# Pacing of the embedding gathers on the GpSimd queue, with a scratch buffer and a semaphore of its own

A Trainium2 kernel in raw Bass, reviewed for correctness before it was run.

## The reference

~~~python
import numpy as np
import jax
import jax.numpy as jnp
def _softmax(x, axis=-1):
    return jax.nn.softmax(x, axis=axis)
def _gelu(x):
    return jax.nn.gelu(x, approximate=True)
def _silu(x):
    return jax.nn.silu(x)
def _sigmoid(x):
    return jax.nn.sigmoid(x)
def _layernorm(x, axis=-1, eps=1e-05):
    m = jnp.mean(x, axis=axis, keepdims=True)
    v = jnp.var(x, axis=axis, keepdims=True)
    return (x - m) / jnp.sqrt(v + eps)
def _scatter_add(tgt, idx, src, axis=0):
    return tgt.at[idx].add(src)
def _segment_sum(src, seg, n):
    return jax.ops.segment_sum(src, seg, n)
kernel_name = 'mk_dlrm_tower_d1_rec_r8_90793b'
def setup_inputs(seed: int=0):
    np.random.seed(seed)
    _w = jnp.asarray
    def _rec_inputs():
        import jax
        import jax.numpy as jnp
        _tk = jax.random.key(seed)
        dense_ctx = jax.random.normal(jax.random.fold_in(_tk, 190), (1024, 16), jnp.float32)
        ids = jnp.stack([jax.random.randint(jax.random.fold_in(_tk, 200 + f), (1024,), 0, v, jnp.int32) for f, v in enumerate([1250, 12500, 12500, 1250, 125000, 1250, 1000, 12500, 12500, 1250, 12500, 1250, 125000, 125000, 1000, 1000, 12500, 1000, 12500, 1000, 12500, 1000, 1250, 1000, 1250, 1250, 1000, 1000, 1250, 1000, 1000, 1000])], axis=1)
        tbl_0 = 0.05 * jax.random.normal(jax.random.fold_in(_tk, 500 + 0), (1250, 64), jnp.float32)
        tbl_1 = 0.05 * jax.random.normal(jax.random.fold_in(_tk, 500 + 1), (12500, 64), jnp.float32)
        tbl_2 = 0.05 * jax.random.normal(jax.random.fold_in(_tk, 500 + 2), (12500, 64), jnp.float32)
        tbl_3 = 0.05 * jax.random.normal(jax.random.fold_in(_tk, 500 + 3), (1250, 64), jnp.float32)
        tbl_4 = 0.05 * jax.random.normal(jax.random.fold_in(_tk, 500 + 4), (125000, 64), jnp.float32)
        tbl_5 = 0.05 * jax.random.normal(jax.random.fold_in(_tk, 500 + 5), (1250, 64), jnp.float32)
        tbl_6 = 0.05 * jax.random.normal(jax.random.fold_in(_tk, 500 + 6), (1000, 64), jnp.float32)
        tbl_7 = 0.05 * jax.random.normal(jax.random.fold_in(_tk, 500 + 7), (12500, 64), jnp.float32)
        tbl_8 = 0.05 * jax.random.normal(jax.random.fold_in(_tk, 500 + 8), (12500, 64), jnp.float32)
        tbl_9 = 0.05 * jax.random.normal(jax.random.fold_in(_tk, 500 + 9), (1250, 64), jnp.float32)
        tbl_10 = 0.05 * jax.random.normal(jax.random.fold_in(_tk, 500 + 10), (12500, 64), jnp.float32)
        tbl_11 = 0.05 * jax.random.normal(jax.random.fold_in(_tk, 500 + 11), (1250, 64), jnp.float32)
        tbl_12 = 0.05 * jax.random.normal(jax.random.fold_in(_tk, 500 + 12), (125000, 64), jnp.float32)
        tbl_13 = 0.05 * jax.random.normal(jax.random.fold_in(_tk, 500 + 13), (125000, 64), jnp.float32)
        tbl_14 = 0.05 * jax.random.normal(jax.random.fold_in(_tk, 500 + 14), (1000, 64), jnp.float32)
        tbl_15 = 0.05 * jax.random.normal(jax.random.fold_in(_tk, 500 + 15), (1000, 64), jnp.float32)
        tbl_16 = 0.05 * jax.random.normal(jax.random.fold_in(_tk, 500 + 16), (12500, 64), jnp.float32)
        tbl_17 = 0.05 * jax.random.normal(jax.random.fold_in(_tk, 500 + 17), (1000, 64), jnp.float32)
        tbl_18 = 0.05 * jax.random.normal(jax.random.fold_in(_tk, 500 + 18), (12500, 64), jnp.float32)
        tbl_19 = 0.05 * jax.random.normal(jax.random.fold_in(_tk, 500 + 19), (1000, 64), jnp.float32)
        tbl_20 = 0.05 * jax.random.normal(jax.random.fold_in(_tk, 500 + 20), (12500, 64), jnp.float32)
        tbl_21 = 0.05 * jax.random.normal(jax.random.fold_in(_tk, 500 + 21), (1000, 64), jnp.float32)
        tbl_22 = 0.05 * jax.random.normal(jax.random.fold_in(_tk, 500 + 22), (1250, 64), jnp.float32)
        tbl_23 = 0.05 * jax.random.normal(jax.random.fold_in(_tk, 500 + 23), (1000, 64), jnp.float32)
        tbl_24 = 0.05 * jax.random.normal(jax.random.fold_in(_tk, 500 + 24), (1250, 64), jnp.float32)
        tbl_25 = 0.05 * jax.random.normal(jax.random.fold_in(_tk, 500 + 25), (1250, 64), jnp.float32)
        tbl_26 = 0.05 * jax.random.normal(jax.random.fold_in(_tk, 500 + 26), (1000, 64), jnp.float32)
        tbl_27 = 0.05 * jax.random.normal(jax.random.fold_in(_tk, 500 + 27), (1000, 64), jnp.float32)
        tbl_28 = 0.05 * jax.random.normal(jax.random.fold_in(_tk, 500 + 28), (1250, 64), jnp.float32)
        tbl_29 = 0.05 * jax.random.normal(jax.random.fold_in(_tk, 500 + 29), (1000, 64), jnp.float32)
        tbl_30 = 0.05 * jax.random.normal(jax.random.fold_in(_tk, 500 + 30), (1000, 64), jnp.float32)
        tbl_31 = 0.05 * jax.random.normal(jax.random.fold_in(_tk, 500 + 31), (1000, 64), jnp.float32)
        _rk = jax.random.fold_in(_tk, 7)
        W_top1 = 0.0441942 * jax.random.normal(jax.random.fold_in(_tk, 801), (512, 512), jnp.float32)
        W_top2 = 0.0441942 * jax.random.normal(jax.random.fold_in(_tk, 802), (512, 256), jnp.float32)
        W_top3 = 0.0625 * jax.random.normal(jax.random.fold_in(_tk, 803), (256, 1), jnp.float32)
        b_top1 = jnp.zeros((512,), jnp.float32)
        b_top2 = jnp.zeros((256,), jnp.float32)
        return (dense_ctx, ids, tbl_0, tbl_1, tbl_2, tbl_3, tbl_4, tbl_5, tbl_6, tbl_7, tbl_8, tbl_9, tbl_10, tbl_11, tbl_12, tbl_13, tbl_14, tbl_15, tbl_16, tbl_17, tbl_18, tbl_19, tbl_20, tbl_21, tbl_22, tbl_23, tbl_24, tbl_25, tbl_26, tbl_27, tbl_28, tbl_29, tbl_30, tbl_31, W_top1, b_top1, W_top2, b_top2, W_top3)
    dense_ctx, ids, tbl_0, tbl_1, tbl_2, tbl_3, tbl_4, tbl_5, tbl_6, tbl_7, tbl_8, tbl_9, tbl_10, tbl_11, tbl_12, tbl_13, tbl_14, tbl_15, tbl_16, tbl_17, tbl_18, tbl_19, tbl_20, tbl_21, tbl_22, tbl_23, tbl_24, tbl_25, tbl_26, tbl_27, tbl_28, tbl_29, tbl_30, tbl_31, W_top1, b_top1, W_top2, b_top2, W_top3 = _rec_inputs()
    def _L0_rec_setup():
        import jax, jax.numpy as jnp
        import numpy as np
        BATCH = 256
        NUM_FIELDS = 32
        EMBED = 64
        NPAIRS = NUM_FIELDS * (NUM_FIELDS - 1) // 2
        ROW, COL = np.triu_indices(NUM_FIELDS, k=1)
        ROW = jnp.asarray(ROW)
        COL = jnp.asarray(COL)
        key = jax.random.key(seed)
        k1, k2 = jax.random.split(key)
        emb_inputs = jax.random.normal(k1, (BATCH, NUM_FIELDS, EMBED), dtype=jnp.float32)
        fan_in = NPAIRS * EMBED
        fan_out = EMBED * EMBED
        std = float(np.sqrt(2.0 / (fan_in + fan_out)))
        kernel = jax.random.normal(k2, (EMBED, NPAIRS, EMBED), dtype=jnp.float32) * std
        return {'emb_inputs': emb_inputs, 'kernel': kernel}
    _L0_rec_all = _L0_rec_setup()
    _L0_rec_in = {k: v for k, v in _L0_rec_all.items() if k in ('kernel',)}
    del _L0_rec_all
    return {'dense_ctx': dense_ctx, 'ids': ids, 'tbl_0': tbl_0, 'tbl_1': tbl_1, 'tbl_2': tbl_2, 'tbl_3': tbl_3, 'tbl_4': tbl_4, 'tbl_5': tbl_5, 'tbl_6': tbl_6, 'tbl_7': tbl_7, 'tbl_8': tbl_8, 'tbl_9': tbl_9, 'tbl_10': tbl_10, 'tbl_11': tbl_11, 'tbl_12': tbl_12, 'tbl_13': tbl_13, 'tbl_14': tbl_14, 'tbl_15': tbl_15, 'tbl_16': tbl_16, 'tbl_17': tbl_17, 'tbl_18': tbl_18, 'tbl_19': tbl_19, 'tbl_20': tbl_20, 'tbl_21': tbl_21, 'tbl_22': tbl_22, 'tbl_23': tbl_23, 'tbl_24': tbl_24, 'tbl_25': tbl_25, 'tbl_26': tbl_26, 'tbl_27': tbl_27, 'tbl_28': tbl_28, 'tbl_29': tbl_29, 'tbl_30': tbl_30, 'tbl_31': tbl_31, 'W_top1': W_top1, 'b_top1': b_top1, 'W_top2': W_top2, 'b_top2': b_top2, 'W_top3': W_top3, 'L0_rec_kernel': _L0_rec_in['kernel']}
def reference(dense_ctx, ids, tbl_0, tbl_1, tbl_2, tbl_3, tbl_4, tbl_5, tbl_6, tbl_7, tbl_8, tbl_9, tbl_10, tbl_11, tbl_12, tbl_13, tbl_14, tbl_15, tbl_16, tbl_17, tbl_18, tbl_19, tbl_20, tbl_21, tbl_22, tbl_23, tbl_24, tbl_25, tbl_26, tbl_27, tbl_28, tbl_29, tbl_30, tbl_31, W_top1, b_top1, W_top2, b_top2, W_top3, L0_rec_kernel):
    import jax
    import jax.numpy as jnp
    def _L0_rec_ref(emb_inputs, kernel):
        import jax, jax.numpy as jnp
        import numpy as np
        BATCH = 256
        NUM_FIELDS = 32
        EMBED = 64
        NPAIRS = NUM_FIELDS * (NUM_FIELDS - 1) // 2
        ROW, COL = np.triu_indices(NUM_FIELDS, k=1)
        ROW = jnp.asarray(ROW)
        COL = jnp.asarray(COL)
        p = emb_inputs[:, ROW]
        q = emb_inputs[:, COL]
        kp = jnp.einsum('bpj,ipj->bpi', p, kernel)
        outputs = jnp.sum(kp * q, axis=-1)
        return outputs[:, None, :]
    e = jnp.stack([tbl_0[ids[:, 0]], tbl_1[ids[:, 1]], tbl_2[ids[:, 2]], tbl_3[ids[:, 3]], tbl_4[ids[:, 4]], tbl_5[ids[:, 5]], tbl_6[ids[:, 6]], tbl_7[ids[:, 7]], tbl_8[ids[:, 8]], tbl_9[ids[:, 9]], tbl_10[ids[:, 10]], tbl_11[ids[:, 11]], tbl_12[ids[:, 12]], tbl_13[ids[:, 13]], tbl_14[ids[:, 14]], tbl_15[ids[:, 15]], tbl_16[ids[:, 16]], tbl_17[ids[:, 17]], tbl_18[ids[:, 18]], tbl_19[ids[:, 19]], tbl_20[ids[:, 20]], tbl_21[ids[:, 21]], tbl_22[ids[:, 22]], tbl_23[ids[:, 23]], tbl_24[ids[:, 24]], tbl_25[ids[:, 25]], tbl_26[ids[:, 26]], tbl_27[ids[:, 27]], tbl_28[ids[:, 28]], tbl_29[ids[:, 29]], tbl_30[ids[:, 30]], tbl_31[ids[:, 31]]], axis=1)
    z = _L0_rec_ref(e, L0_rec_kernel)
    z = z.reshape(z.shape[0], -1)
    h = jnp.concatenate([z, dense_ctx], axis=1)
    h = jnp.maximum(h @ W_top1 + b_top1, 0.0)
    h = jnp.maximum(h @ W_top2 + b_top2, 0.0)
    y = h @ W_top3
    return y
_drawn_inputs = setup_inputs
def setup_inputs(seed=0):
    import zlib
    import numpy as np
    out = dict(_drawn_inputs(seed))
    spreads = {'b_top1': (0.0, 0.1), 'b_top2': (0.0, 0.1)}
    factors = {'tbl_0': 8.0,
     'tbl_1': 8.0,
     'tbl_2': 8.0,
     'tbl_3': 8.0,
     'tbl_4': 8.0,
     'tbl_5': 8.0,
     'tbl_6': 8.0,
     'tbl_7': 8.0,
     'tbl_8': 8.0,
     'tbl_9': 8.0,
     'tbl_10': 8.0,
     'tbl_11': 8.0,
     'tbl_12': 8.0,
     'tbl_13': 8.0,
     'tbl_14': 8.0,
     'tbl_15': 8.0,
     'tbl_16': 8.0,
     'tbl_17': 8.0,
     'tbl_18': 8.0,
     'tbl_19': 8.0,
     'tbl_20': 8.0,
     'tbl_21': 8.0,
     'tbl_22': 8.0,
     'tbl_23': 8.0,
     'tbl_24': 8.0,
     'tbl_25': 8.0,
     'tbl_26': 8.0,
     'tbl_27': 8.0,
     'tbl_28': 8.0,
     'tbl_29': 8.0,
     'tbl_30': 8.0,
     'tbl_31': 8.0,
     'L0_rec_kernel': 8.0}
    for name, (base, spread) in spreads.items():
        noise = np.random.default_rng([zlib.crc32(name.encode()), seed]).standard_normal(out[name].shape)
        drawn = base * np.exp(spread * noise) if base else spread * noise
        out[name] = jnp.asarray(drawn.astype(out[name].dtype))
    for name, factor in factors.items():
        out[name] = (out[name] * factor).astype(out[name].dtype)
    return out
~~~

## The kernel before

This version passed the check below.

~~~python
import numpy as np
import concourse.bass as bass
from concourse import mybir
from contextlib import ExitStack
BATCH, FIELDS, EMBED, DENSE = 1024, 32, 64, 16
PAIRS = FIELDS * (FIELDS - 1) // 2
HID1, HID2 = 512, 256
P = 128
TILES = FIELDS // 2
SIZE = 256
BLOCKS = BATCH // SIZE
SUBS = SIZE // P
K_ORDER = []
for tile in range(TILES):
    K_ORDER += [((tile, s), (tile, s + 1)) for s in range(0, tile - 1, 2)]
    if tile % 4 == 3:
        K_ORDER.append(((tile - 2, tile - 3), (tile, tile - 1)))
    if tile % 8 == 7:
        K_ORDER.append((tile, None))
NK = len(K_ORDER)
IN_PASSES = [((tile, 0), (tile, 1)) for tile in range(2, TILES)]
DOUBLES = [double for double in K_ORDER if double not in IN_PASSES]
ND = len(DOUBLES)
QUADS = ND // 2
SLOTS = 16
ZGROUPS, ZROWS = 2, 4
NP = len(IN_PASSES) // 2 * SUBS
SUMS = 16
assert NK == 62 and ND == 48 and QUADS == 24 and NP == 14 and len(IN_PASSES) * 8 + DENSE == P
def k_of(d):
    return K_ORDER.index(DOUBLES[d])
def self_tile(tile, bank, half, side):
    return tile - 7 + 4 * side + 2 * bank + half
def z_row(d, bank, half, side):
    q, first = divmod(d, 2)
    column_tile = 32 * (2 * first + bank)
    return (side, column_tile + 2 * q + half) if q < SLOTS else (2, column_tile + 16 * side + 2 * (q - SLOTS) + half)
def pass_row(tile, bank, field):
    return 8 * (tile - 2) + 4 * bank + field
def tile_of(d):
    return DOUBLES[d][0] if DOUBLES[d][1] is None else DOUBLES[d][1][0]
def pass_of(j):
    return 2 + 2 * (j // SUBS), j % SUBS
URING, PRING, CRING, RING, LANES = 3, 8, 3, 8, 8
BURST = 4
def quads_behind(n):
    return range(max(0, n // 2 - 3), n // 2 - 1) if n % BURST == BURST - 1 else range(0)
LOOKED_UP = BLOCKS * TILES
SMALL, CHUNKS = 1000, 8
PART = SMALL // CHUNKS
BY_VECTOR = 6
BY_SCALAR = CHUNKS - BY_VECTOR
SPLIT = ((0, 112), (112, PART))
FIELD_AT = list(range(FIELDS))
for here, there in ((4, 14), (5, 15), (7, 17), (8, 19), (9, 21)):
    FIELD_AT[here], FIELD_AT[there] = there, here
FRONT = (2, 3, 0, 1, 4)
BY_PRODUCT = tuple(m for m, tile in enumerate(FRONT) if tile >= 2)
PRODUCTS, FIRST_SMALL = len(BY_PRODUCT), 4
def tile_at(m):
    b, tile = divmod(m, TILES)
    return b, FRONT[tile] if b == 0 and tile < len(FRONT) else tile
IN_Z_PS = BY_PRODUCT[1:]
def copied_first(m):
    return max([n + 1 for n in range(m) if (n in IN_Z_PS) == (m in IN_Z_PS)], default=0) if m < len(FRONT) else m
def rows_needed(b, tile):
    return b * TILES + max(FRONT.index(t) if b == 0 and t in FRONT else t for t in range(tile + 1)) + 1
def lane_count(m):
    return 32 * SUBS * (m // LANES + (m % LANES not in BY_PRODUCT))
AHEAD = 30
def pieces_in_front(m):
    return max(0, (4 * m - AHEAD) * (ND + NP) // (4 * TILES))
K_FIRST = [min(d for d, double in enumerate(K_ORDER) if (double[1] or double)[0] == tile) for tile in range(2, TILES)] + [NK]
K_AFTER_TILE = [max(0, tile - 3) for tile in range(2, TILES)]
START, GATHER, LANDING = 3.2, 1.25, 2.35
PIECE, QUAD, TURN, TRANSPOSE, COPY, FOLD, FILL, PRODUCT, COMPARE = 0.87, 0.87, 0.17, 0.33, 0.55, 0.5, 0.23, 3.5, 3.8
class Plan:
    def __init__(self):
        self.order, self.before, self.behind, self.quads, self.sums, self.folded = [], [], [], [], [], []
        self.fill = [0] * LOOKED_UP
        self.now, self.copied, self.issued, self.there, self.done, self.here = 5.6, 0, START, [], [], []
        self.open, self.passes, self.summed, self.folds, self.doubles, self.through, self.marks = [], 0, [], 0, 0, [0], [(0, 0, 0)]
        while self.doubles < BLOCKS * ND:
            self.step()
        while self.open:
            self.add_sums(SUMS, 0)
    def landed(self, m):
        while len(self.there) <= m:
            n = len(self.there)
            if n in BY_PRODUCT:
                self.there.append(6.0 + COMPARE * (tile_at(n)[1] - 1) - PRODUCT)
                continue
            self.issued = max(self.issued, self.done[n - RING] if n >= RING else 0, self.through[pieces_in_front(n)]) + 2 * SUBS * GATHER
            self.there.append(self.issued - GATHER + LANDING)
        return self.there[m]
    def count(self):
        m = len(self.done)
        return 2 if m >= TILES and m % 2 == 0 else 1
    def next_there(self):
        return self.landed(len(self.done) + self.count() - 1)
    def left(self):
        n = self.doubles
        while n < BLOCKS * ND and rows_needed(n // ND, tile_of(n % ND)) <= len(self.done):
            n += 1
        return n - self.doubles
    def pass_there(self):
        b, j = divmod(self.passes, NP)
        return b < BLOCKS and len(self.open) < CRING and rows_needed(b, pass_of(j)[0] + 1) <= len(self.done)
    def transpose(self, into):
        m, count = len(self.done), self.count()
        if self.next_there() > self.now:
            if m < len(FRONT) and m not in BY_PRODUCT:
                self.fill[m] = int(0.8 * (self.next_there() - self.now) / FILL)
            self.now = self.next_there()
        into.append((m, count))
        if m in BY_PRODUCT:
            self.now = max(self.now + PRODUCT, 6.0 + COMPARE * (tile_at(m)[1] - 1))
        else:
            self.now += TURN + TRANSPOSE * count
        self.done += [self.now] * count
        self.copied = self.now + COPY
    def step(self):
        left, more = self.left(), len(self.done) < LOOKED_UP
        if more and (left == 0 or left == 1 and len(self.done) < TILES):
            if self.next_there() > self.now and self.pass_there():
                self.add_pass()
                return
            self.transpose(self.here)
            if left == 0:
                if self.left() and self.pass_there():
                    self.add_pass()
                if len(self.done) < TILES or not self.left():
                    return
        self.add_double()
    def append(self, what):
        self.order.append(what)
        self.before.append(self.here)
        self.here = []
        self.behind.append([])
        self.quads.append(range(0))
        self.sums.append([])
        self.folded.append(None)
        self.now += PIECE
        self.through.append(self.now + PIECE)
        self.mark()
        self.add_sums(6 if len(self.open) == CRING or self.doubles >= (BLOCKS - 1) * ND else 4, 2)
    def mark(self, quads=0):
        self.marks.append((self.now, len(self.order), quads or self.marks[-1][2]))
    def in_front(self, m, part):
        first, last = (next(mark[0] for mark in self.marks if mark[1] == n * (ND + NP)) for n in (1, BLOCKS))
        due = first + (last - first) / (4 * (LOOKED_UP - TILES)) * (4 * (m - TILES) - AHEAD + part)
        return max(mark for mark in self.marks if mark[0] <= max(0, due))
    def add_double(self):
        n = self.doubles
        b, d = divmod(n, ND)
        if self.left() and rows_needed(b, tile_of(d)) == len(self.done):
            self.now = max(self.now, self.copied)
        self.append((b, d, None))
        self.doubles += 1
        if n % BURST == BURST - 1:
            if self.pass_there():
                self.add_pass()
            if self.pass_there() and len(self.open) < 2:
                self.add_pass()
            if len(self.done) < LOOKED_UP and self.next_there() <= self.now - 1.5:
                self.transpose(self.behind[-1])
            self.quads[-1] = quads_behind(n)
            self.now += TURN
            for quad in self.quads[-1]:
                self.now += QUAD
                self.mark(quad + 1)
            self.now += TURN
            if self.summed and len(self.order) > self.summed[0] + 3:
                self.summed.pop(0)
                self.folded[-1] = self.folds
                self.folds += 1
                self.now += FOLD
    def add_pass(self):
        b, j = divmod(self.passes, NP)
        self.append((b, None, j))
        self.open.append([len(self.order) - 1, b, j, 0])
        self.passes += 1
    def add_sums(self, count, distance):
        while count > 0 and self.open and self.open[0][0] <= len(self.order) - 1 - distance:
            n, b, j, first = self.open[0]
            end = min(SUMS, first + count)
            count -= end - first
            self.sums[-1].append((b, j, first, end))
            self.open[0][3] = end
            if end == SUMS:
                self.open.pop(0)
                if j == NP - 1:
                    self.summed.append(len(self.order))
PLAN = Plan()
AT = {what: n for n, what in enumerate(PLAN.order)}
PIECES = len(PLAN.order)
SELFS = [(b, d) for b, d, _ in PLAN.order if d is not None and DOUBLES[d][1] is None]
assert PIECES == len(AT) == BLOCKS * (ND + NP) and PLAN.folds == BLOCKS
def tower(nc, ids, first_ids, tables, kern, dense, w1, b1, w2, b2, w3, out):
    f32, f32r, u32 = mybir.dt.float32, mybir.dt.float32r, mybir.dt.uint32
    ALU, ACT = mybir.AluOpType, mybir.ActivationFunctionType
    with ExitStack() as ctx:
        def sb(name, shape, dt=f32):
            return ctx.enter_context(nc.sbuf_tensor(name, shape, dt))
        def pb(name, shape):
            return ctx.enter_context(nc.psum_tensor(name, shape, f32))
        def sem(name):
            return ctx.enter_context(nc.semaphore(name))
        k_sb = sb("k_sb", [P, NK, 2, P])
        rows = sb("rows", [P, TILES, BATCH])
        nat = sb("nat", [P, RING, SUBS, P])
        nat01 = sb("nat01", [P, 2, SUBS, 2, P])
        prod = sb("prod", [P, PRING, 2, 2, SIZE])
        with nc.sbuf_tensor("id_row", [1, 2 * SIZE * PRODUCTS], f32r) as id_row, nc.sbuf_tensor("one_row", [1, PART], f32r) as one_row:
            pass
        pass_prod = sb("pass_prod", [P, CRING, 2, 2, SIZE])
        z_nat = sb("z_nat", [P, 2, SUBS, P])
        zT = sb("zT", [P, ZROWS, BATCH])
        by_self = sb("by_self", [P, 2, 2, SIZE])
        w3_sb = sb("w3_sb", [P, HID2 // P])
        b1_sb = sb("b1_sb", [P, HID1 // P])
        b2_sb = sb("b2_sb", [P, HID2 // P])
        y_sb = sb("y_sb", [P, BATCH // 4])
        ids_sb = sb("ids_sb", [P, BATCH // P * FIELDS], u32)
        ident = sb("ident", [P, P])
        row_number = sb("row_number", [P, CHUNKS])
        sel = sb("sel", [P, 62])
        w1_sb, w2_sb = rows[:, :, 0:P], rows[:, 0:HID1 * HID2 // P // P, P:2 * P]
        def cols_of(b):
            return slice(b * SIZE, (b + 1) * SIZE)
        k_flat = k_sb.rearrange("p d s n -> p (d s n)")
        small = [rows[0:PART, n, 2 * SIZE:] for n in range(4)]
        ones = [rows[0:PART, 4 + n, 2 * SIZE:] for n in range(12)] + [zT[0:PART, n, 2 * SIZE:] for n in range(4)]
        for t in range(2, PRODUCTS):
            spare = k_flat[0:PART, (NK - 20 * (t - 1)) * 2 * P:(NK - 20 * (t - 2)) * 2 * P].rearrange("p (x n) -> p x n", n=2 * SIZE)
            small += [spare[:, CHUNKS + h] for h in range(2)]
            ones += [spare[:, c] for c in range(CHUNKS)]
        small = [table.rearrange("p (c n) -> p c n", c=CHUNKS) for table in small]
        one_line = prod.rearrange("p r b s n -> p (r b s n)")[0:1]
        small_ids = one_line[:, 0:2 * SIZE * PRODUCTS].bitcast(u32)
        id_numbers = prod.rearrange("p r b s n -> p (r b s n)")[0:PART, 20 * SIZE:20 * SIZE + 2 * SIZE * PRODUCTS].rearrange("p (t n) -> p t n", t=PRODUCTS)
        one_line = one_line[:, 8 * SIZE:8 * SIZE + PART]
        def h1T(g, cols):
            return k_flat[:, g * BATCH + cols.start:g * BATCH + cols.stop]
        def h2T(g, cols):
            return k_flat[:, (4 + g) * BATCH + cols.start:(4 + g) * BATCH + cols.stop]
        u_ps = pb("u_ps", [P, URING, 2, 2, SIZE])
        t_ps = pb("t_ps", [P, 2, SUBS, P])
        z_ps = pb("z_ps", [P, 2, SIZE])
        id_ps = [u_ps[0:PART, URING - 1, n].rearrange("p h n -> p (h n)") for n in range(2)]
        u_flat = u_ps.rearrange("p r h s n -> p (r h) (s n)")
        def h_ps(n):
            return u_flat[:, n % 6, :]
        ids_in, ident_zero, ident_ready = sem("ids_in"), sem("ident_zero"), sem("ident_ready")
        row_number_ready, ones_ready = sem("row_number_ready"), sem("ones_ready")
        distance_ready, ones_by_act = sem("distance_ready"), sem("ones_by_act")
        small_ids_in, small_table_in = sem("small_ids_in"), [sem(f"small_table_in{t}") for t in range(PRODUCTS)]
        one_line_ready, one_row_ready, ids_copied, id_row_ready, ids_spread = sem("one_line_ready"), sem("one_row_ready"), sem("ids_copied"), sem("id_row_ready"), sem("ids_spread")
        sel_zero, sel_ready = sem("sel_zero"), sem("sel_ready")
        gathered = [sem(f"gathered{s}") for s in range(LANES)]
        transposed, rows_ready, by_self_in = sem("transposed"), sem("rows_ready"), sem("by_self_in")
        k_in = [sem(f"k_in{n}") for n in range(TILES)]
        u_ready, prod_ready, summed, z_out = sem("u_ready"), sem("prod_ready"), sem("summed"), sem("z_out")
        z_zero, pass_summed, z_transposed, zT_out = sem("z_zero"), sem("pass_summed"), sem("z_transposed"), sem("zT_out")
        dense_in = [sem(f"dense_in{b}") for b in range(BLOCKS)]
        w1_in, w2_in, small_in = sem("w1_in"), sem("w2_in"), sem("small_in")
        h1_ps_ready, h1_ready, h2_ps_ready, h2_ready = sem("h1_ps_ready"), sem("h1_ready"), sem("h2_ps_ready"), sem("h2_ready")
        y_ps_ready, y_ready, stored = sem("y_ps_ready"), sem("y_ready"), sem("stored")
        def nat_of(m, s):
            b, tile = tile_at(m)
            return nat01[:, b % 2, s, tile, :] if tile < 2 else nat[:, m % RING, s, :]
        block_done = [max(AT[b, ND - 1, None], AT[b, None, NP - 1]) + 1 for b in range(BLOCKS)]
        block = ctx.enter_context(nc.Block())
        @block.gpsimd
        def _(pool):
            nc.gpsimd.memset(ident[:], 0.0).then_inc(ident_zero, 1)
            pool.wait_ge(ident_zero, 1)
            nc.gpsimd.affine_select(out=ident[:], in_=ident[:], compare_op=ALU.not_equal, fill=1.0, base=0,
                                    pattern=[[-1, P]], channel_multiplier=1).then_inc(ident_ready, 1)
            nc.gpsimd.iota(row_number[:], [[1, CHUNKS]], base=0, channel_multiplier=CHUNKS,
                           allow_small_or_imprecise_dtypes=True).then_inc(row_number_ready, 1)
            pool.wait_ge(ids_in, 16)
            for m in range(LOOKED_UP):
                if m in BY_PRODUCT:
                    continue
                b, tile = tile_at(m)
                if m >= LANES:
                    pool.wait_ge(transposed, m - LANES + 1)
                if tile == 0 and b >= 2:
                    pool.wait_ge(prod_ready, AT[b - 2, None, NP - 1] + 1)
                for n in range(SUBS):
                    for h in range(2):
                        _, pieces, quads = PLAN.in_front(m, 2 * n + h)
                        if pieces:
                            pool.wait_ge(u_ready, pieces)
                        if quads:
                            pool.wait_ge(summed, quads)
                        f = 2 * tile + h
                        col = (b * SUBS + n) * FIELDS + f
                        pool.indirect_dma_start(
                            nat_of(m, n)[:, h * EMBED:(h + 1) * EMBED], None, tables[f],
                            bass.IndirectOffsetOnAxis(ids_sb[:, col:col + 1], 0)).then_inc(gathered[m % LANES], 16)
            for m in range(LOOKED_UP - LANES, LOOKED_UP):
                pool.wait_ge(gathered[m % LANES], lane_count(m))
        @block.sync
        def _(sp):
            sp.dma_start(ids_sb[:], ids).then_inc(ids_in, 16)
            sp.dma_start(small_ids, first_ids).then_inc(small_ids_in, 16)
            def small_load(t):
                for h in range(2):
                    table = tables[FIRST_SMALL + 2 * t + h].rearrange("(p c) n -> p c n", c=CHUNKS)
                    for first, end in SPLIT:
                        sp.dma_start(small[2 * t + h][first:end], table[first:end]).then_inc(small_table_in[t], 16)
            for t in range(PRODUCTS):
                small_load(t)
            def by_self_load(n):
                b, d = SELFS[n]
                tile = DOUBLES[d][0]
                sp.wait_ge(rows_ready, b * TILES + tile + 1)
                if n > 0:
                    sp.wait_ge(prod_ready, AT[SELFS[n - 1] + (None,)] + 1)
                for bank in range(2):
                    for half in range(2):
                        t = self_tile(tile, bank, half, 0)
                        sp.dma_start(by_self[EMBED * half:EMBED * (half + 1), :, bank, :],
                                     rows[EMBED * (1 - bank):EMBED * (2 - bank), t:t + 5:4, cols_of(b)]).then_inc(by_self_in, 16)
            def dense_load(b):
                sp.dma_start(z_nat[:, b % 2, :, P - DENSE:P], dense[:, b * SUBS:(b + 1) * SUBS, :]).then_inc(dense_in[b], 16)
            for n, (first, end) in enumerate(zip(K_FIRST, K_FIRST[1:])):
                if K_AFTER_TILE[n] == 8:
                    by_self_load(0)
                if n == 0:
                    sp.wait_ge(gathered[FRONT.index(0)], lane_count(FRONT.index(0)))
                if K_AFTER_TILE[n]:
                    sp.wait_ge(transposed, K_AFTER_TILE[n])
                sp.dma_start(k_sb[:, first:end], kern[:, first:end]).then_inc(k_in[n + 2], 16)
            sp.dma_start(w3_sb[:], w3).then_inc(small_in, 16)
            sp.dma_start(b1_sb[:], b1).then_inc(small_in, 16)
            sp.dma_start(b2_sb[:], b2).then_inc(small_in, 16)
            sp.wait_ge(z_zero, 1)
            dense_load(0)
            dense_load(1)
            by_self_load(1)
            sp.wait_ge(prod_ready, block_done[0])
            sp.dma_start(w1_sb, w1).then_inc(w1_in, 16)
            sp.dma_start(w2_sb, w2).then_inc(w2_in, 16)
            for b in range(1, BLOCKS):
                by_self_load(2 * b)
                if b + 1 < BLOCKS:
                    sp.wait_ge(z_transposed, b)
                    dense_load(b + 1)
                by_self_load(2 * b + 1)
            sp.wait_ge(y_ready, 1)
            sp.dma_start(out.rearrange("o (k n) -> (o k) n", k=4), y_sb[0:P:32, :]).then_inc(stored, 16)
            sp.wait_ge(stored, 16)
        @block.scalar
        def _(act):
            def rows_out(m, count):
                b, tile = tile_at(m)
                act.wait_ge(transposed, m + count)
                if m in IN_Z_PS:
                    nc.scalar.activation(rows[:, tile, cols_of(b)], z_ps[:, 0], ACT.Copy).then_inc(rows_ready, 1)
                else:
                    nc.scalar.activation(rows[:, tile:tile + count, cols_of(b)],
                                         t_ps[:, 0:count].rearrange("p t n c -> p t (n c)"), ACT.Copy).then_inc(rows_ready, count)
            def add_along(b, j, first, end):
                tile, s = pass_of(j)
                if first == 0:
                    act.wait_ge(prod_ready, AT[b, None, j] + 1)
                for x in range(first, end):
                    bank, t, field = x // 8, x // 4 % 2, x % 4
                    row = pass_row(tile + t, bank, field)
                    of = pass_prod[:, (b * NP + j) % CRING, bank, t, field * EMBED:(field + 1) * EMBED]
                    op = nc.scalar.activation(of, of, ACT.Copy, accum_out=z_nat[:, b % 2, s, row:row + 1])
                if end == SUMS:
                    op.then_inc(pass_summed, 1)
            def z_evacuate(b, g):
                act.wait_ge(summed, b * QUADS + min(QUADS, (g + 1) * SLOTS))
                if g == 0:
                    nc.scalar.activation(zT[:, 0:2, cols_of(b)], z_ps[:], ACT.Copy).then_inc(z_out, 1)
                else:
                    nc.scalar.activation(zT[:, 2, cols_of(b)], z_ps[:, 0, :], ACT.Copy).then_inc(z_out, 1)
            def zT_evacuate(b):
                act.wait_ge(z_transposed, b + 1)
                nc.scalar.activation(zT[:, ZROWS - 1, cols_of(b)], t_ps[:, 0].rearrange("p n c -> p (n c)"), ACT.Copy).then_inc(zT_out, 1)
            act.wait_ge(ident_ready, 1)
            nc.scalar.activation(y_sb[:, 0:1], ident[:, 0:1], ACT.Copy)
            for t in range(PRODUCTS):
                act.wait_ge(ids_spread, t + 1)
                nc.scalar.activation(id_numbers[:, t], id_ps[t % 2], ACT.Copy).then_inc(ids_copied, 1)
            def make_ones(t):
                for c in range(BY_VECTOR, CHUNKS):
                    nc.scalar.activation(ones[t * CHUNKS + c], id_numbers[:, t], ACT.Abs, scale=-1.0, bias=row_number[0:PART, c:c + 1]).then_inc(distance_ready, 1)
                for c in range(BY_VECTOR, CHUNKS):
                    act.wait_ge(distance_ready, t * BY_SCALAR + c - BY_VECTOR + 1)
                    nc.scalar.activation(ones[t * CHUNKS + c], ones[t * CHUNKS + c], ACT.Relu, scale=-1.0, bias=1.0).then_inc(ones_by_act, 1)
            act.wait_ge(row_number_ready, 1)
            act.wait_ge(ids_copied, PRODUCTS)
            for t in range(2):
                make_ones(t)
            for n, (b, d, j) in enumerate(PLAN.order):
                for m, count in PLAN.before[n]:
                    if m == len(FRONT):
                        act.wait_ge(z_zero, 1)
                    rows_out(m, count)
                    if m in BY_PRODUCT[:-2]:
                        make_ones(BY_PRODUCT.index(m) + 2)
                for which in PLAN.sums[n]:
                    add_along(*which)
                for m, count in PLAN.behind[n]:
                    rows_out(m, count)
                for q in PLAN.quads[n]:
                    if q % QUADS in (SLOTS - 1, QUADS - 1):
                        z_evacuate(q // QUADS, q % QUADS // SLOTS)
                if PLAN.folded[n] is not None:
                    zT_evacuate(PLAN.folded[n])
            z_evacuate(BLOCKS - 1, ZGROUPS - 1)
            act.wait_ge(small_in, 48)
            def h1_out(n):
                m, cols = n % 4, slice(n // 4 * 512, (n // 4 + 1) * 512)
                act.wait_ge(h1_ps_ready, n + 1)
                nc.scalar.activation(h1T(m, cols), h_ps(n), ACT.Relu, bias=b1_sb[:, m:m + 1]).then_inc(h1_ready, 1)
            for n in range(8):
                h1_out(n)
            for n in range(4):
                m, cols = n % 2, slice(n // 2 * 512, (n // 2 + 1) * 512)
                act.wait_ge(h2_ps_ready, n + 1)
                nc.scalar.activation(h2T(m, cols), h_ps(8 + n), ACT.Relu, bias=b2_sb[:, m:m + 1]).then_inc(h2_ready, 1)
            act.wait_ge(y_ps_ready, 1)
            nc.scalar.activation(y_sb[0:97, :], h_ps(12)[0:97, 0:(BATCH // 4)], ACT.Copy).then_inc(y_ready, 1)
        @block.vector
        def _(dve):
            nc.vector.memset(one_line, 1.0).then_inc(one_line_ready, 1)
            nc.vector.memset(sel[:], 0.0).then_inc(sel_zero, 1)
            nc.vector.memset(z_nat[:], 0.0).then_inc(z_zero, 1)
            dve.wait_ge(one_line_ready, 1)
            nc.vector.tensor_copy(one_row[:], one_line).then_inc(one_row_ready, 1)
            dve.wait_ge(sel_zero, 1)
            nc.vector.memset(sel[0:EMBED, 30:31], 1.0).then_inc(sel_ready, 1)
            nc.vector.memset(sel[EMBED:P, 31:32], 1.0).then_inc(sel_ready, 1)
            dve.wait_ge(small_ids_in, 16)
            for t in range(PRODUCTS):
                part = slice(2 * SIZE * t, 2 * SIZE * (t + 1))
                nc.vector.tensor_copy(id_row[:, part], small_ids[:, part]).then_inc(id_row_ready, 1)
            dve.wait_ge(row_number_ready, 1)
            for n in range(PRODUCTS * CHUNKS):
                t, c = divmod(n, CHUNKS)
                if c >= BY_VECTOR:
                    continue
                dve.wait_ge(ids_copied, t + 1)
                for h in range(2):
                    half = slice(SIZE * h, SIZE * (h + 1))
                    nc.vector.tensor_scalar(ones[n][:, half], id_numbers[:, t, half], row_number[0:PART, c:c + 1], None, ALU.is_equal).then_inc(ones_ready, 1)
            def multiply_double(n, b, d):
                u, a = u_ps[:, n % URING], b * ND + d
                to = prod[:, a % PRING]
                dve.wait_ge(u_ready, n + 1)
                if a >= PRING:
                    dve.wait_ge(summed, (a - PRING) // 2 + 1)
                one, two = DOUBLES[d]
                if two is not None:
                    by = rows[:, one[1]:two[1] + 1:two[1] - one[1], cols_of(b)]
                    nc.vector.tensor_tensor(to, u, by.unsqueeze(1).to_broadcast([P, 2, 2, SIZE]), ALU.mult).then_inc(prod_ready, 1)
                else:
                    dve.wait_ge(by_self_in, 64 * (SELFS.index((b, d)) + 1))
                    nc.vector.tensor_tensor(to, u, by_self.rearrange("p s b n -> p b s n"), ALU.mult).then_inc(prod_ready, 1)
            def multiply_pass(n, b, j):
                u, k = u_ps[:, n % URING], b * NP + j
                dve.wait_ge(u_ready, n + 1)
                if k >= CRING:
                    dve.wait_ge(pass_summed, k - CRING + 1)
                by = nat01[:, b % 2, pass_of(j)[1]].rearrange("p t n -> p (t n)").unsqueeze(1).unsqueeze(1)
                nc.vector.tensor_tensor(pass_prod[:, k % CRING], u, by.to_broadcast([P, 2, 2, SIZE]), ALU.mult).then_inc(prod_ready, 1)
            for n, (b, d, j) in enumerate(PLAN.order):
                if d is not None:
                    multiply_double(n, b, d)
                else:
                    multiply_pass(n, b, j)
        @block.tensor
        def _(pe):
            def fill(n, count):
                if count and n >= URING:
                    pe.wait_ge(prod_ready, n - URING + 1)
                for _ in range(count):
                    nc.tensor.matmul(u_ps[:, n % URING, 0, 0, 0:P], ident[:], ident[:], start=True, stop=True)
            def transpose(m, count, folds):
                for t in range(m, m + count):
                    pe.wait_ge(gathered[t % LANES], lane_count(t))
                pe.wait_ge(rows_ready, copied_first(m))
                if folds:
                    pe.wait_ge(zT_out, folds)
                for t in range(count):
                    for s in range(SUBS):
                        op = nc.tensor.transpose(t_ps[:, t, s, :], nat_of(m + t, s), ident[:])
                op.then_inc(transposed, count)
            def spread_ids(t):
                pe.wait_ge(id_row_ready, t + 1)
                if t >= 2:
                    pe.wait_ge(ids_copied, t - 1)
                nc.tensor.matmul(id_ps[t % 2], one_row[:], id_row[:, 2 * SIZE * t:2 * SIZE * (t + 1)], start=True, stop=True).then_inc(ids_spread, 1)
            def look_up(m):
                t = tile_at(m)[1] - 2
                place = z_ps[:, 0] if m in IN_Z_PS else t_ps[:, 0].rearrange("p s n -> p (s n)")
                pe.wait_ge(small_table_in[t], 16 * len(SPLIT) * 2)
                if copied_first(m):
                    pe.wait_ge(rows_ready, copied_first(m))
                for c in range(CHUNKS):
                    for h in range(2):
                        if c < BY_VECTOR:
                            pe.wait_ge(ones_ready, 2 * (t * BY_VECTOR + c) + h + 1)
                        else:
                            pe.wait_ge(ones_by_act, t * BY_SCALAR + c - BY_VECTOR + 1)
                        op = nc.tensor.matmul(place[EMBED * h:EMBED * (h + 1)], small[2 * t + h][:, c],
                                              ones[t * CHUNKS + c][:, SIZE * h:SIZE * (h + 1)], start=c == 0, stop=c == CHUNKS - 1)
                op.then_inc(transposed, 1)
            def fold(b, tiles):
                pe.wait_ge(pass_summed, (b + 1) * NP)
                pe.wait_ge(dense_in[b], 16)
                pe.wait_ge(rows_ready, tiles)
                if b > 0:
                    pe.wait_ge(zT_out, b)
                for s in range(SUBS):
                    op = nc.tensor.transpose(t_ps[:, 0, s, :], z_nat[:, b % 2, s, :], ident[:])
                op.then_inc(z_transposed, 1)
            def interact(n, b, d):
                if n >= URING:
                    pe.wait_ge(prod_ready, n - URING + 1)
                pe.wait_ge(rows_ready, rows_needed(b, tile_of(d)))
                for side in range(2):
                    u = u_ps[:, n % URING, :, side, :]
                    if DOUBLES[d][1] is not None:
                        tile = DOUBLES[d][side][0]
                        for h in range(2):
                            part = slice(EMBED * h, EMBED * (h + 1))
                            op = nc.tensor.matmul(u[:, h, :], k_sb[part, k_of(d), side, :], rows[part, tile, cols_of(b)], start=True, stop=True)
                    else:
                        for turn in range(2):
                            for h in range(2):
                                half = turn ^ h
                                tile = self_tile(DOUBLES[d][0], h, half, side)
                                part, into = slice(EMBED * h, EMBED * (h + 1)), slice(EMBED * half, EMBED * (half + 1))
                                op = nc.tensor.matmul(u[into, h, :], k_sb[part, k_of(d), side, into],
                                                      rows[part, tile, cols_of(b)], start=True, stop=True)
                op.then_inc(u_ready, 1)
            def interact_pass(n, b, j):
                first, s = pass_of(j)
                at = b * SIZE + s * P
                if n >= URING:
                    pe.wait_ge(prod_ready, n - URING + 1)
                pe.wait_ge(rows_ready, rows_needed(b, first + 1))
                for t in range(2):
                    k = K_ORDER.index(((first + t, 0), (first + t, 1)))
                    for h in range(2):
                        part = slice(EMBED * h, EMBED * (h + 1))
                        op = nc.tensor.matmul(u_ps[:, n % URING, h, t, :], rows[part, first + t, at:at + P],
                                              k_sb[part, k].rearrange("p s n -> p (s n)"), start=True, stop=True)
                op.then_inc(u_ready, 1)
            def add_up(quad):
                b, q = divmod(quad, QUADS)
                g, slot = divmod(q, SLOTS)
                if slot == 0 and (b, g) != (0, 0):
                    pe.wait_ge(z_out, b * ZGROUPS + g)
                pe.wait_ge(prod_ready, AT[b, 2 * q + 1, None] + 1)
                a, last = 2 * quad, slot == SLOTS - 1 or q == QUADS - 1
                if g == 0:
                    for k in range(4):
                        op = nc.tensor.matmul(z_ps[32 * k:32 * k + 32, :, :], sel[:, 30 - 2 * slot:62 - 2 * slot],
                                              prod[:, (a + k // 2) % PRING, k % 2], start=slot == 0, stop=last)
                else:
                    for side in range(2):
                        row = 16 * side + 2 * slot
                        for k in range(4):
                            op = nc.tensor.matmul(z_ps[32 * k:32 * k + 32, 0, :], sel[:, 30 - row:62 - row],
                                                  prod[:, (a + k // 2) % PRING, k % 2, side], start=slot == side == 0, stop=last and side == 1)
                op.then_inc(summed, 1)
            pe.wait_ge(ident_ready, 1)
            pe.wait_ge(one_row_ready, 1)
            fill(0, 4)
            for t in range(PRODUCTS):
                spread_ids(t)
            pe.wait_ge(sel_ready, 2)
            k_here, tiles, folds = 1, 0, 0
            for n, (b, d, j) in enumerate(PLAN.order):
                for m, count in PLAN.before[n]:
                    fill(n, PLAN.fill[m])
                    if m in BY_PRODUCT:
                        look_up(m)
                    else:
                        transpose(m, count, folds)
                    tiles += count
                needed = tile_of(d) if d is not None else pass_of(j)[0] + 1
                while k_here < needed:
                    k_here += 1
                    pe.wait_ge(k_in[k_here], 16)
                if d is not None:
                    interact(n, b, d)
                else:
                    interact_pass(n, b, j)
                for m, count in PLAN.behind[n]:
                    transpose(m, count, folds)
                    tiles += count
                for quad in PLAN.quads[n]:
                    add_up(quad)
                if PLAN.folded[n] is not None:
                    fold(PLAN.folded[n], tiles)
                    folds += 1
            for quad in range(BLOCKS * QUADS - BURST // 2, BLOCKS * QUADS):
                add_up(quad)
            def h1_product(n):
                m, cols = n % 4, slice(n // 4 * 512, (n // 4 + 1) * 512)
                for r in range(ZROWS):
                    op = nc.tensor.matmul(h_ps(n), w1_sb[:, r * (HID1 // P) + m, :], zT[:, r, cols], start=r == 0, stop=r == ZROWS - 1)
                op.then_inc(h1_ps_ready, 1)
            pe.wait_ge(w1_in, 16)
            pe.wait_ge(z_out, (BLOCKS - 2) * ZGROUPS)
            pe.wait_ge(zT_out, BLOCKS - 2)
            pe.wait_ge(prod_ready, PIECES)
            for n in range(4):
                h1_product(n)
            pe.wait_ge(z_out, BLOCKS * ZGROUPS)
            pe.wait_ge(zT_out, BLOCKS)
            for n in range(4, 8):
                if n >= 6:
                    pe.wait_ge(h1_ready, n - 5)
                h1_product(n)
            pe.wait_ge(w2_in, 16)
            for n in range(4):
                m, cols = n % 2, slice(n // 2 * 512, (n // 2 + 1) * 512)
                pe.wait_ge(h1_ready, max(4 * (n // 2 + 1), n + 3))
                for g in range(HID1 // P):
                    op = nc.tensor.matmul(h_ps(8 + n), w2_sb[:, g * (HID2 // P) + m, :], h1T(g, cols), start=g == 0, stop=g == HID1 // P - 1)
                op.then_inc(h2_ps_ready, 1)
            pe.wait_ge(small_in, 48)
            for g in range(HID2 // P):
                for k in range(4):
                    if k % 2 == 0:
                        pe.wait_ge(h2_ready, k + g + 1)
                    op = nc.tensor.matmul(h_ps(12)[32 * k:32 * k + 1, 0:(BATCH // 4)], w3_sb[:, g:g + 1], h2T(g, slice(k * (BATCH // 4), (k + 1) * (BATCH // 4))),
                                          start=g == 0, stop=g == HID2 // P - 1)
            op.then_inc(y_ps_ready, 1)
def kernel(**inputs):
    import concourse.bacc as bacc
    from concourse.bass_utils import run_bass_kernel_spmd
    nc = bacc.Bacc("TRN2", target_bir_lowering=False, num_devices=1)
    arrays = {}
    def dram(name, a):
        a = np.ascontiguousarray(a)
        arrays[name] = a
        return nc.dram_tensor(name, a.shape, mybir.dt.from_np(a.dtype), kind="ExternalInput").ap()
    k_in = np.asarray(inputs["L0_rec_kernel"])
    w1_in = np.asarray(inputs["W_top1"])
    first = [r * (2 * FIELDS - r - 1) // 2 - r - 1 for r in range(FIELDS)]
    k_rows = np.zeros((2, EMBED, NK, 2, 2, EMBED), k_in.dtype)
    w1_rows = np.zeros((ZROWS, P, HID1), w1_in.dtype)
    for k, double in enumerate(K_ORDER):
        for side in range(2):
            for bank in range(2):
                for half in range(2):
                    if double[1] is not None:
                        tile, s = double[side]
                        moves, other = FIELD_AT[2 * tile + bank], FIELD_AT[2 * s + half]
                    else:
                        t = self_tile(double[0], bank, half, side)
                        moves, other = FIELD_AT[2 * t + bank], FIELD_AT[2 * t + 1 - bank]
                    pair = first[min(moves, other)] + max(moves, other)
                    k_rows[bank, :, k, side, half] = k_in[:, pair] if moves > other else k_in[:, pair].T
                    if double in DOUBLES:
                        w1_rows[z_row(DOUBLES.index(double), bank, half, side)] = w1_in[pair]
                    else:
                        w1_rows[ZROWS - 1, pass_row(tile, bank, 2 * s + half)] = w1_in[pair]
    w1_rows[ZROWS - 1, P - DENSE:P] = w1_in[PAIRS:]
    ids = np.asarray(inputs["ids"])[:, FIELD_AT]
    first_ids = ids[0:SIZE, FIRST_SMALL:FIRST_SMALL + 2 * PRODUCTS].T.reshape(1, -1).view(np.uint32)
    ids = ids.reshape(BATCH // P, P, FIELDS).transpose(1, 0, 2).reshape(P, -1).view(np.uint32)
    args = [dram("ids", ids), dram("first_ids", first_ids), [dram(f"tbl_{f}", np.asarray(inputs[f"tbl_{f}"])) for f in FIELD_AT],
            dram("kern", k_rows.reshape(P, NK, 2, P)), dram("dense", np.asarray(inputs["dense_ctx"]).reshape(BATCH // P, P, DENSE).transpose(1, 0, 2)),
            dram("w1", w1_rows.transpose(1, 0, 2).reshape(P, -1, P)), dram("b1", np.asarray(inputs["b_top1"]).reshape(-1, P).T),
            dram("w2", np.asarray(inputs["W_top2"]).reshape(-1, P, HID2).transpose(1, 0, 2).reshape(P, -1, P)),
            dram("b2", np.asarray(inputs["b_top2"]).reshape(-1, P).T),
            dram("w3", np.asarray(inputs["W_top3"]).reshape(-1, P).T)]
    out = nc.dram_tensor("out", (1, BATCH), mybir.dt.float32, kind="ExternalOutput").ap()
    tower(nc, *args, out)
    r = run_bass_kernel_spmd(nc, [arrays], core_ids=[0])
    return r.results[0]["out"].reshape(BATCH, 1)
~~~

## The change

From the thirteenth looked-up tile on, the GpSimd queue puts a small memset of a scratch buffer in front of every indirect gather and waits for that memset to complete. This spaces out descriptor generation for the gathers, so that they no longer go out back to back. The data path, the plan of pieces and the waits that guard each buffer stay as they were.

~~~diff
--- before.py
+++ after.py
@@ -67,8 +67,9 @@
     return b * TILES + max(FRONT.index(t) if b == 0 and t in FRONT else t for t in range(tile + 1)) + 1
 def lane_count(m):
     return 32 * SUBS * (m // LANES + (m % LANES not in BY_PRODUCT))
 AHEAD = 30
+SPACED = 12
 def pieces_in_front(m):
     return max(0, (4 * m - AHEAD) * (ND + NP) // (4 * TILES))
 K_FIRST = [min(d for d, double in enumerate(K_ORDER) if (double[1] or double)[0] == tile) for tile in range(2, TILES)] + [NK]
 K_AFTER_TILE = [max(0, tile - 3) for tile in range(2, TILES)]
@@ -224,8 +225,9 @@
         ids_sb = sb("ids_sb", [P, BATCH // P * FIELDS], u32)
         ident = sb("ident", [P, P])
         row_number = sb("row_number", [P, CHUNKS])
         sel = sb("sel", [P, 62])
+        zeros = sb("zeros", [P, P])
         w1_sb, w2_sb = rows[:, :, 0:P], rows[:, 0:HID1 * HID2 // P // P, P:2 * P]
         def cols_of(b):
             return slice(b * SIZE, (b + 1) * SIZE)
         k_flat = k_sb.rearrange("p d s n -> p (d s n)")
@@ -250,8 +252,9 @@
         id_ps = [u_ps[0:PART, URING - 1, n].rearrange("p h n -> p (h n)") for n in range(2)]
         u_flat = u_ps.rearrange("p r h s n -> p (r h) (s n)")
         def h_ps(n):
             return u_flat[:, n % 6, :]
+        zeros_there = sem("zeros_there")
         ids_in, ident_zero, ident_ready = sem("ids_in"), sem("ident_zero"), sem("ident_ready")
         row_number_ready, ones_ready = sem("row_number_ready"), sem("ones_ready")
         distance_ready, ones_by_act = sem("distance_ready"), sem("ones_by_act")
         small_ids_in, small_table_in = sem("small_ids_in"), [sem(f"small_table_in{t}") for t in range(PRODUCTS)]
@@ -294,8 +297,11 @@
                         if pieces:
                             pool.wait_ge(u_ready, pieces)
                         if quads:
                             pool.wait_ge(summed, quads)
+                        if m >= SPACED:
+                            nc.gpsimd.memset(zeros[:], 0.0).then_inc(zeros_there, 1)
+                            pool.wait_ge(zeros_there, 4 * (m - SPACED) + 2 * n + h + 1)
                         f = 2 * tile + h
                         col = (b * SUBS + n) * FIELDS + f
                         pool.indirect_dma_start(
                             nat_of(m, n)[:, h * EMBED:(h + 1) * EMBED], None, tables[f],
~~~

## The check

The check is the build for the chip, then a run in the instruction-level simulator with its race detector on. The run must end, and the outputs must be finite and agree with the reference within bounds. The ways it can end:

A. it passes
B. a data race: two accesses to the same memory (SBUF, PSUM or DRAM) that nothing orders, a PSUM bank conflict among them
C. a semaphore race: a wait that different increments can meet, or an increment or clear that is not ordered with a wait and can change what the wait sees
D. deadlock or hang: instructions wait on each other for ever, whether the build finds the cycle, the simulator stops, or the run times out
E. NaN or inf turns up in an output or on the way
F. wrong values: finite, but they differ from the reference by more than the check allows
G. a read of memory that was never written or still holds another tile's data, or an access out of bounds
H. the build refuses the kernel: no space, an operand or instruction that the hardware rules do not allow, or a check of the builder such as low-precision accumulation
I. the chip stops the program with an error

## The review, before the run

**What the change adds.** There are three additions: the buffer `zeros = sb("zeros", [P, P])`, the semaphore `zeros_there`, and a memset plus a wait before each gather with `m >= SPACED`. No other engine names either object.

**Semaphore counts.**
- `BY_PRODUCT` is derived from `FRONT = (2, 3, 0, 1, 4)` and equals (0, 1, 4). The `continue` therefore never fires for m of 12 or more.
- Each such m runs four inner trips, and each trip issues one memset with `.then_inc(zeros_there, 1)`.
- The wait value is `4 * (m - SPACED) + 2 * n + h + 1`. At m = 12 it takes the values 1, 2, 3, 4, and at m = 13 it starts at 5.
- At m = 63, n = 1, h = 1 it is 4·51 + 4 = 208, which equals 52 tiles × 4 memsets. Every wait asks for exactly the number of memsets issued so far.
- Only this queue raises the semaphore, one at a time, and each rise is waited for before the next memset. No wait can be met by a different increment.

**The buffer `zeros`.** Successive memsets write the same bytes. The Trainium skill's "GPSIMD Engine Reference" says consecutive Pool instructions do not act as a barrier between the cores. Here `pool.wait_ge(zeros_there, ...)` stands between each memset and the next, so the rewrites are ordered. Nothing reads `zeros`, so there is no read to order and no value to get wrong.

**Guards now in front of the memset.** The waits on `transposed`, `prod_ready`, `u_ready` and `summed` used to come directly before the gather. They now come before the memset. Even if such a wait is attached to the memset itself, the gather waits for that memset's completion. The order through `nat` and `nat01` therefore still holds:
- `nat[m % RING]` is refilled only after `transposed` reaches m − 7.
- `nat01[b % 2]` is refilled only after the last pass of block b − 2.

**Deadlock.** The memset waits for nothing that was not already waited for. The pacing wait depends only on an instruction already issued on the same queue. `PLAN.in_front` and `Plan` are unchanged, so the graph of waits gains no edge to another engine. Gathers may land later, but every transpose of gathered rows waits on `gathered[t % LANES]` at `lane_count(t)`, and the Vector engine's pass multiplies read `nat01` behind those transposes, through `u_ready`. Those counts are untouched, because `zeros_there` is separate from the lane semaphores.

**Space, the place that deserves the least trust.** Bytes per partition:
- `k_sb` 63488, `rows` 65536, `nat` 8192, `nat01` 4096
- `prod` 32768, `pass_prod` 12288, `z_nat` 2048, `zT` 16384, `by_self` 4096
- `w3_sb`, `b1_sb` and `b2_sb` 32 together, `y_sb` 1024, `ids_sb` 1024
- `ident` 512, `row_number` 32, `sel` 248

That is 211768 before the change and 212280 with the new 512. The Trainium skill's "SBUF — State Buffer" gives 224 KiB less 16 KiB of descriptor scratch, which is 212992. About 700 bytes remain. Rounding every small tensor up to 128 bytes gives 212736, which still fits. A few builder constants could take some of the rest but should fit too.

**Aliasing.** `id_row` and `one_row` are freed before `pass_prod` is allocated, and that part of the order is unchanged. `zeros` comes last, after `sel`, so no earlier address moves.

**Semaphore supply.** The kernel uses roughly 70 semaphores, below the 256 on the core, of which some are reserved.

**Operand rules.** A GpSimd memset of an fp32 `[P, P]` SBUF tile is the same instruction form that already fills `ident`. It touches no PSUM.

**Numerics and uninitialised reads.** No computed value changes, and no new read is introduced.

**Contention.** GpSimd and the Vector engine share an SBUF port pair, so 208 extra memsets may cost time. That affects speed and not results.

**Timing exposure.** Later gathers shift the relative timing of PE, ACT and DVE. The uses of `u_ps`, `t_ps`, `z_ps`, `prod` and `pass_prod` are held by explicit counts on `prod_ready`, `rows_ready`, `summed`, `z_out`, `zT_out` and `pass_summed`, not by timing.

Chances: A 93%, B 1.5%, C 1%, D 1%, E 0.3%, F 0.5%, G 0.4%, H 2%, I 0.3%.

Forecast: A

## The result

The version passed the check. It also gave the right result on a Trainium2 chip.

## An earlier try

An earlier version of this change failed with a data race:

~~~text
RaceCondition: Single-core race (core 0)
WRITE(k_sb) without proper synchronization with prior op WRITE(k_sb) that updates k_in13 to 16, but this WRITE only waited on k_in13 >= 0. The prior op is SDMA packets on HWDGE queue of SP (qSPDynamicHW) engines 0,1,2,3,4,5,6,7,8,9,10,11,12,13,14,15 (#29 on engine 0).
Prior Instruction I-1755 :  SP DMACopy wait:S[transposed]>=10 out=[dt.float32@k_sb_set+10240:[[15872, 128], [1, 1536]]] in=[dt.float32@kern_set+10240:[[15872, 128], [1, 1536]]] queue=qSPDynamicHW mode=Copy oob_is_err=True cce_op=AluOpType.bypass single_packet=False ant_dge_precooked=True  update:S[k_in13]+=16
Current Instruction I-197 :  PL Memset wait:S[summed]>=2 out=[dt.float32@k_sb_set+10752:[[15872, 125], [1, 5120]]] mode=Const constant=0  update:S[spare_zero]++1
Prior Instruction Traceback:
  File
~~~

From that version to this one:

~~~diff
--- before.py
+++ after.py
@@ -226,7 +226,7 @@
         ident = sb("ident", [P, P])
         row_number = sb("row_number", [P, CHUNKS])
         sel = sb("sel", [P, 62])
-        spare = sb("spare", [P, P])
+        zeros = sb("zeros", [P, P])
         w1_sb, w2_sb = rows[:, :, 0:P], rows[:, 0:HID1 * HID2 // P // P, P:2 * P]
         def cols_of(b):
             return slice(b * SIZE, (b + 1) * SIZE)
@@ -253,7 +253,7 @@
         u_flat = u_ps.rearrange("p r h s n -> p (r h) (s n)")
         def h_ps(n):
             return u_flat[:, n % 6, :]
-        spare_zero = sem("spare_zero")
+        zeros_there = sem("zeros_there")
         ids_in, ident_zero, ident_ready = sem("ids_in"), sem("ident_zero"), sem("ident_ready")
         row_number_ready, ones_ready = sem("row_number_ready"), sem("ones_ready")
         distance_ready, ones_by_act = sem("distance_ready"), sem("ones_by_act")
@@ -299,8 +299,8 @@
                         if quads:
                             pool.wait_ge(summed, quads)
                         if m >= SPACED:
-                            nc.gpsimd.memset(spare[:], 0.0).then_inc(spare_zero, 1)
-                            pool.wait_ge(spare_zero, 4 * (m - SPACED) + 2 * n + h + 1)
+                            nc.gpsimd.memset(zeros[:], 0.0).then_inc(zeros_there, 1)
+                            pool.wait_ge(zeros_there, 4 * (m - SPACED) + 2 * n + h + 1)
                         f = 2 * tile + h
                         col = (b * SUBS + n) * FIELDS + f
                         pool.indirect_dma_start(
~~~

## Which parts matter

Each of these was run through the same check:

- the change without its part at lines 298 to 298 (from `f = 2 * tile + h`) of the kernel before: passed the check

## Why

**The place that decides it is the name of the scratch buffer.** The earlier try differs from this version only in two names: `spare` became `zeros`, and `spare_zero` became `zeros_there`. The memset, the wait and the counts are the same. So the rename alone turned a data race into a pass.

In the earlier try, `spare = sb("spare", [P, P])` stood above the loop `for t in range(2, PRODUCTS):`. That loop assigns `spare = k_flat[0:PART, ...]`, and the GpSimd block comes after it. `PRODUCTS` is 3, so the loop runs once, with t = 2. The slice goes from (62 − 20)·256 = 10752 to 62·256 = 15872, which is 5120 elements on 125 partitions. The race report shows exactly this memset output: `k_sb_set+10752:[[15872, 125], [1, 5120]]`.

The write it collided with is the load of tile 13's weights, 1536 elements from 10240. The two share 10752 to 11776. The memset shown waits on `summed`, and the detector found no wait on `k_in13` before it.

In this version `zeros` is bound once, at `zeros = sb("zeros", [P, P])`, and `nc.gpsimd.memset(zeros[:], 0.0)` is its only use. The memset therefore reaches a buffer that nothing but these memsets touches.

**The rewrites of `zeros`.** `pool.wait_ge(zeros_there, 4 * (m - SPACED) + 2 * n + h + 1)` stands after each memset on the same queue. It asks for 1 at m = 12, n = 0, h = 0, and for 208 at m = 63, n = 1, h = 1. Each value is the number of memsets issued so far, so each rewrite starts after the one before has ended.

**The count depends on no tile being skipped.** `BY_PRODUCT` is (0, 1, 4) and `SPACED` is 12, so the `continue` never removes a memset that the formula counts. With `SPACED` at 4, tile m = 4 would be skipped. The first memset would then come at m = 5, where the wait asks for 5 with one increment made, and the queue would stop there (not run).

**The gathers' own guards.** The waits on `transposed`, `prod_ready`, `u_ready` and `summed` now stand before the memset. The earlier try's report shows such a wait carried by the memset itself, `wait:S[summed]>=2`. The gather comes after the wait on the memset's completion, so it still runs behind those guards.

**Deadlock.** The only new wait is for an instruction already issued on the same queue. The memset needs nothing that the gather did not need before.

**Space.** The SBUF tensors that are live together come to 212280 bytes per partition. The build accepted them.

**What the part left out shows.** Without the memset and the wait, and with the buffer and semaphore kept, the check also passed. The pacing is therefore not needed to pass the check. No run shows whether it changes the kernel's time. Nor is there a run with the memset kept and its wait removed, so whether that wait is needed for the check is not settled.

## On a chip

The version also gave the right result on the chip, but nothing shown says whether the pacing helps the time there. The wait on `zeros_there` after each memset means that the rewrites of `zeros` do not rely on the order of consecutive Pool instructions.

## The review in hindsight

The forecast was right. The steps that decided it were "No other engine names either object" and the count from 1 to 208 against the memsets issued. The first stands for a private buffer, which the earlier try lacked: there `spare` was assigned again as a view of `k_sb` before the GpSimd block, although no other engine's block used the name `spare` either.

The review states this property without showing that the Python name is bound only once. Its "Aliasing" paragraph looks at addresses and allocation order alone. The assignment `spare = k_flat[...]` in the same function shows why the name deserves a line of its own.

One real flaw is in "Contention". By the time m = 12 passes its wait for `transposed` at 5, the lookup products are finished and the Vector engine has only the piece multiplies left. Each of those takes `u` from PSUM and one SBUF input. By the Trainium skill's "SBUF — State Buffer", a Vector instruction with at most one SBUF input, outside the 2-port modes, does not contend with GpSimd. The port pair is thus not a reason for these memsets to slow those multiplies; their own time on the GpSimd queue remains.

## What to carry to other kernels

When a change adds a buffer to a long builder function, search that function for every other assignment to the same Python name. An instruction that looks as if it writes a private scratch tile may write a view of live data, and the printed output range of the instruction shows which. When a wait value is computed from loop indices, check that no `continue` skips an increment that the formula counts.
